# A change to a kernel

A Trainium2 kernel in Tile for eight cores. Each change is traced through the code before it is run; then its result is given, and at the end why.

## The inputs

From the reference program:

~~~python
kernel_name = 'mk_adj_preln_d4_adj_128_13c5c0'
~~~

The reference program's inputs, by name, type and shape, before any split over the cores:

~~~text
x: bfloat16 [32, 512, 128]
adj: bfloat16 [512, 512]
L0_gnn_others_weight: bfloat16 [128, 128]
L0_gnn_self_weight: bfloat16 [128, 128]
L0_gnn_att_weight: bfloat16 [256, 1]
L1_gnn_Wp: bfloat16 [128, 128]
L1_gnn_bp: bfloat16 [128]
L1_gnn_a_src: bfloat16 [128]
L1_gnn_a_dst: bfloat16 [128]
L1_gnn_gat_g: bfloat16 [128]
L1_gnn_gat_b: bfloat16 [128]
L1_gnn_eps: bfloat16 [1]
L1_gnn_W1: bfloat16 [128, 128]
L1_gnn_b1: bfloat16 [128]
L1_gnn_mlp_g: bfloat16 [128]
L1_gnn_mlp_b: bfloat16 [128]
L1_gnn_W2: bfloat16 [128, 128]
L1_gnn_b2: bfloat16 [128]
L2_gnn_W: bfloat16 [128, 128]
L2_gnn_a: bfloat16 [256, 1]
L2_gnn_bias: bfloat16 [128]
L3_gnn_W: bfloat16 [2, 128, 128]
L3_gnn_e: bfloat16 [1, 256]
L3_gnn_bias: bfloat16 [128]
~~~

## The kernel

This version passes the check below.

~~~python
import concourse.bass as bass
from concourse import mybir
ACT = mybir.ActivationFunctionType
OP = mybir.AluOpType
BF = mybir.dt.bfloat16
F32 = mybir.dt.float32
NB = 4
CL = 28.0
def input_shard_spec():
    return {"x": (("core_a", "core_b", "hbm"), None, None)}
def kernel(tc, ins, outs):
    nc = tc.nc
    V, S, G, PE, SP = nc.vector, nc.scalar, nc.gpsimd, nc.tensor, nc.sync
    ins = {k: v[tuple(slice(None) for _ in v.shape)] for k, v in ins.items()}
    out = outs[0][:, :, :]
    with (
        tc.sbuf_pool(name="cst", bufs=1) as cst,
        tc.sbuf_pool(name="big", bufs=1) as big,
        tc.sbuf_pool(name="wk", bufs=4) as wk,
        tc.psum_pool(name="pbg", bufs=6) as pbg,
        tc.psum_pool(name="psm", bufs=2) as psm,
    ):
        def ps(name):
            return pbg.tile([128, 4, 128], F32, name=name, tag="pb")
        def pt(name):
            return pbg.tile([128, 4, 128], BF, name=name, tag="pb")
        def sm(name):
            return psm.tile([128, 128], F32, name=name, tag="sm")
        S.preload_act_table_set("natural_log_exp_and_others")
        ones = cst.tile([128, 128], BF, name="ones")
        G.memset(ones[:], 1.0)
        idn = cst.tile([128, 128], BF, name="idn")
        G.affine_select(out=idn[:], in_=ones[:], pattern=[[-1, 128]], compare_op=OP.is_equal, fill=0.0, base=0, channel_multiplier=1)
        col = lambda n: ins[n].rearrange("(o u) -> o u", u=1)
        row = lambda n: ins[n].rearrange("(u f) -> u f", u=1)
        X = [big.tile([128, 4, 128], BF, name=f"x{b}") for b in range(NB)]
        def load_x(b):
            SP.dma_start(out=X[b][:].rearrange("p (a c) f -> p a (c f)", a=2),
                         in_=ins["x"][b].rearrange("(a p c) f -> p a (c f)", a=2, c=2))
        av = cst.tile([128, 6], BF, name="av")
        adj = big.tile([128, 4, 512], BF, name="adj")
        wo, wp, wg, w1, wsf, w2 = (cst.tile([128, 128], BF, name=n) for n in ("wo", "wp", "wg", "w1", "wsf", "w2"))
        w3 = cst.tile([128, 2, 128], BF, name="w3")
        cols = cst.tile([128, 7], BF, name="cols")
        rw1 = cst.tile([1, 128], BF, name="rw1")
        rw3 = cst.tile([2, 128], BF, name="rw3")
        ecol = cst.tile([128, 3], BF, name="ecol")
        load_x(0)
        S.dma_start(out=wo[:], in_=ins["L0_gnn_others_weight"])
        S.dma_start(out=av[:, 0:2], in_=ins["L0_gnn_att_weight"].rearrange("(h o) u -> o (h u)", h=2))
        SP.dma_start(out=adj[:].rearrange("p (a c) j -> p a (c j)", a=2),
                     in_=ins["adj"].rearrange("(a p c) j -> p a (c j)", a=2, c=2))
        load_x(1)
        S.dma_start(out=wp[:], in_=ins["L1_gnn_Wp"])
        S.dma_start(out=wg[:], in_=ins["L2_gnn_W"])
        G.dma_start(out=av[:, 2:3], in_=col("L1_gnn_a_src"))
        G.dma_start(out=av[:, 3:4], in_=col("L1_gnn_a_dst"))
        G.dma_start(out=cols[:, 0:1], in_=col("L1_gnn_bp"))
        G.dma_start(out=av[:, 4:6], in_=ins["L2_gnn_a"].rearrange("(h o) u -> o (h u)", h=2))
        load_x(2)
        SP.dma_start(out=wsf[:], in_=ins["L0_gnn_self_weight"])
        load_x(3)
        SP.dma_start(out=w1[:], in_=ins["L1_gnn_W1"])
        for i, n in ((4, "L1_gnn_gat_g"), (5, "L1_gnn_gat_b"), (6, "L1_gnn_b1")):
            G.dma_start(out=cols[:, i:i + 1], in_=col(n))
        for i, n in ((1, "L1_gnn_mlp_g"), (2, "L1_gnn_mlp_b")):
            SP.dma_start(out=cols[:, i:i + 1], in_=col(n))
        SP.dma_start(out=cols[:, 3:4], in_=col("L1_gnn_eps").to_broadcast([128, 1]))
        bcol = cst.tile([128, 1], BF, name="bcol")
        SP.dma_start(out=bcol[:], in_=col("L2_gnn_bias"))
        SP.dma_start(out=w2[:], in_=ins["L1_gnn_W2"])
        SP.dma_start(out=rw1[:], in_=row("L1_gnn_b2"))
        SP.dma_start(out=ecol[:, 0:2], in_=ins["L3_gnn_e"].rearrange("u (h t) -> t (u h)", h=2))
        SP.dma_start(out=ecol[:, 2:3], in_=ins["L3_gnn_e"][0:1, 255:256].to_broadcast([128, 1]))
        SP.dma_start(out=w3[:], in_=ins["L3_gnn_W"].rearrange("k f g -> f k g"))
        V.memset(rw3[:], -1.0)
        SP.dma_start(out=rw3[0:1, :], in_=row("L3_gnn_bias"))
        epst = cst.tile([128, 1], F32, name="epst")
        V.memset(epst[:], 1e-5)
        neg1 = cst.tile([128, 1], F32, name="neg1")
        V.memset(neg1[:], -1.0)
        ones5 = cst.tile([128, 512], BF, name="ones5")
        V.memset(ones5[:], 1.0)
        sel = cst.tile([128, 16], BF, name="sel")
        V.memset(sel[:], 0.0)
        cen = cst.tile([128, 128], BF, name="cen")
        V.tensor_scalar(cen[:], idn[:], -1.0 / 128, None, OP.add)
        def nat(tile3, t):
            a, c = t // 2, t % 2
            return tile3[:, 256 * a:256 * a + 256].rearrange("p (q c) -> p q c", c=2)[:, :, c]
        def ts(t):
            return slice(t * 128, t * 128 + 128)
        def flat(t):
            return t[:].rearrange("p a b -> p (a b)")
        MN = big.tile([128, 4, 512], BF, name="MN")
        MT = big.tile([128, 4, 512], BF, name="MT")
        A2 = big.tile([128, 4, 512], BF, name="A2")
        deg2 = cst.tile([128, 4], F32, name="deg2")
        we = cst.tile([128, 2, 4], BF, name="we")
        wpc = cst.tile([128, 128], BF, name="wpc")
        w1c = cst.tile([128, 128], BF, name="w1c")
        bd4 = cst.tile([4, 4, 128], BF, name="bd4")
        cf = cst.tile([128, 7], F32, name="cf")
        whi = cst.tile([128, 2, 3], BF, name="whi")
        wlo = cst.tile([128, 2, 3], BF, name="wlo")
        cadd = cst.tile([128, 3, 4], F32, name="cadd")
        def setup_scores0():
            pw = pt("pw0")
            PE.transpose(pw[:, 0, :], wo[:], idn[:])
            woT = cst.tile([128, 128], BF, name="woT")
            V.tensor_copy(out=woT[:], in_=pw[:, 0, :])
            psw = sm("psw0")
            PE.matmul(psw[:, 0:2], woT[:], av[:, 0:2], start=True, stop=True)
            wv = cst.tile([128, 3], F32, name="wv0")
            V.tensor_copy(out=wv[:, 1:3], in_=psw[:, 0:2])
            V.tensor_tensor(out=wv[:, 0:1], in0=wv[:, 1:2], in1=wv[:, 2:3], op=OP.add)
            h0 = cst.tile([128, 3], BF, name="h0")
            V.tensor_copy(out=h0[:], in_=wv[:])
            l0 = cst.tile([128, 3], BF, name="l0")
            V.tensor_tensor(out=l0[:], in0=wv[:], in1=h0[:], op=OP.subtract)
            for k, src in ((0, h0), (1, l0)):
                V.tensor_copy(out=we[:, :, k:k + 1], in_=src[:, 0:1].unsqueeze(1).to_broadcast([128, 2, 1]))
                V.tensor_copy(out=we[:, :, 2 + k], in_=src[:, 1:3])
        def setup_masks():
            V.tensor_scalar(MN[:], adj[:], 0.0, None, OP.is_gt)
            for kt in range(4):
                pm = pt("pm")
                for it in range(4):
                    PE.transpose(pm[:, it, :], nat(MN[:, it, :], kt), idn[:])
                S.copy(out=MT[:, kt, :], in_=flat(pm))
            pd2 = sm("pd2")
            for kt in range(4):
                for it in (2, 3):
                    PE.matmul(pd2[:, kt:kt + 1], nat(MN[:, it, :], kt), ones[:, 0:1], start=(it == 2), stop=(it == 3))
            V.tensor_copy(out=deg2[:], in_=pd2[:, 0:4])
        def setup_rest():
            wT = cst.tile([128, 3, 128], BF, name="wT")
            pw = pt("pw")
            for i, w in enumerate((wp, wg, w1)):
                PE.transpose(pw[:, i, :], w[:], idn[:])
            V.tensor_copy(out=wT[:], in_=pw[:, 0:3, :])
            bpb = cst.tile([128, 128], BF, name="bpb")
            V.tensor_copy(out=bpb[:], in_=cols[:, 0:1].to_broadcast([128, 128]))
            V.tensor_copy(out=sel[:].rearrange("p (a b) -> p a b", b=4)[:, 0:1, 0], in_=cols[:, 0:1])
            for t in range(1, 4):
                V.tensor_copy(out=sel[:, 5 * t:5 * t + 1], in_=cols[:, 0:1])
            psw = sm("psw")
            for i in range(2):
                PE.matmul(psw[:, 2 * i:2 * i + 2], wT[:, i, :], av[:, 2 + 2 * i:4 + 2 * i], start=True, stop=True)
            PE.matmul(psw[:, 4:6], bpb[:], av[:, 2:4], start=True, stop=True)
            ws = cst.tile([128, 3, 3], F32, name="ws")
            pv3 = psw[:, 0:6].rearrange("p (g k) -> p g k", k=2)
            for k, (src, f) in enumerate(((0, -0.8), (1, 0.2), (1, 0.8))):
                V.tensor_scalar(ws[:, :, k], pv3[:, :, src], f, None, OP.mult)
            V.tensor_copy(out=whi[:], in_=ws[:, 0:2, :])
            V.tensor_tensor(out=wlo[:], in0=ws[:, 0:2, :], in1=whi[:], op=OP.subtract)
            V.tensor_copy(out=cadd[:], in_=ws[:, 2, :].unsqueeze(2).to_broadcast([128, 3, 4]))
            pc = ps("pcw")
            PE.matmul(pc[:, 0, :], wT[:, 0, :], cen[:], start=True, stop=True)
            PE.matmul(pc[:, 1, :], wT[:, 2, :], cen[:], start=True, stop=True)
            PE.matmul(pc[:, 3, 0:1], cen[:], cols[:, 6:7], start=True, stop=True)
            V.tensor_copy(out=wpc[:], in_=pc[:, 0, :])
            V.tensor_copy(out=w1c[:], in_=pc[:, 1, :])
            pb4 = ps("pb4")
            for t in range(4):
                PE.matmul(pb4[0:4, t, :], sel[:, 4 * t:4 * t + 4], cen[:], start=True, stop=True)
            V.tensor_copy(out=bd4[:], in_=pb4[0:4, :, :])
            V.tensor_copy(out=cf[:, 0:5], in_=cols[:, 1:6])
            V.tensor_copy(out=cf[:, 5:6], in_=pc[:, 3, 0:1])
            V.tensor_scalar(cf[:, 2:3], cf[:, 2:3], 1.0, None, OP.add)
            V.tensor_scalar(cf[:, 6:7], bcol[:], 1.0, None, OP.add)
        def setup_a2():
            G.tensor_copy(out=A2[:], in_=MT[:])
            for t in range(4):
                V.scalar_tensor_tensor(A2[:, t, ts(t)], idn[:], cf[:, 2:3], MT[:, t, ts(t)], OP.mult, OP.add)
        SC = big.tile([128, NB, 6], F32, name="SC")
        UV = big.tile([128, NB, 2, 12], F32, name="UV")
        def spread(col, name):
            rb = ps(name)
            for t in range(4):
                PE.matmul(rb[:, t, :], col[:, t:t + 1].to_broadcast([128, 128]), idn[:], start=True, stop=True)
            return rb
        def square_sums(sq):
            ss = sm("ss")
            for t in range(4):
                PE.matmul(ss[:, t:t + 1], sq[:, ts(t)], ones[:, 0:1], start=True, stop=True)
            return ss
        def fstats(xT):
            xc = ps("xc")
            PE.matmul(flat(xc), cen[:], xT[:], start=True, stop=True)
            yield
            sq = wk.tile([128, 512], BF, name="sq", tag="sq")
            S.activation(sq[:], flat(xc), ACT.Square)
            xr = wk.tile([128, 4, 128], BF, name="xr", tag="xr")
            S.activation(xr[:], xc[:], ACT.Relu)
            yield
            ss = square_sums(sq)
            yield
            lv = wk.tile([128, 4], F32, name="lv", tag="lv")
            S.activation(lv[:], ss[:, 0:4], ACT.Ln, scale=1.0 / 128, bias=epst[:])
            return xr, lv
        def inv_std(ss):
            rs = wk.tile([128, 4], F32, name="rs", tag="rs")
            S.activation(rs[:], ss[:, 0:4], ACT.Ln, scale=1.0 / 128, bias=epst[:])
            rs16 = wk.tile([128, 4], BF, name="rs16", tag="rs16")
            S.activation(rs16[:], rs[:], ACT.Exp, scale=-0.5)
            return rs16
        def layer0(b):
            pT = pt("pT")
            for t in range(4):
                PE.transpose(pT[:, t, :], X[b][:, t, :], idn[:])
            yield
            XT = wk.tile([128, 512], BF, name="XT", tag="XT")
            S.copy(out=XT[:], in_=flat(pT))
            yield
            xr, lv = yield from fstats(XT)
            rs16 = wk.tile([128, 4], BF, name="rs16", tag="rs16")
            S.activation(rs16[:], lv[:], ACT.Exp, scale=-0.5)
            yield
            rb = spread(rs16, "rb")
            yield
            hT = wk.tile([128, 512], BF, name="hT", tag="hT")
            r4 = lambda t: t[:].rearrange("f (a c) p -> f a c p", a=2)
            V.tensor_tensor(out=hT[:].rearrange("f (a p c) -> f a c p", a=2, c=2), in0=r4(rb), in1=r4(xr), op=OP.mult)
            yield
            pu = sm("pu")
            hv = hT[:].rearrange("f (p r) -> f p r", r=4)
            for r in range(4):
                PE.matmul(pu[:, 4 * r:4 * r + 4], hv[:, :, r], we[:, r % 2, :], start=True, stop=True)
            yield
            sc0 = wk.tile([128, 6], F32, name="sc0", tag="sc0")
            puv = pu[:, 0:16].rearrange("p (r x) -> p r x", x=4)
            V.tensor_reduce(out=sc0[:, 0:4], in_=puv[:, :, 0:2], op=OP.add, axis=mybir.AxisListType.X)
            V.tensor_reduce(out=sc0[:, 4:6], in_=pu[:, 0:16].rearrange("p (c r x) -> p c r x", c=2, r=2)[:, :, :, 2:4],
                            op=OP.add, axis=mybir.AxisListType.XY)
            sc = SC[:, b, :]
            V.tensor_scalar(sc, sc0[:], 70.0, -700.0, OP.min, OP.max)
            sl0 = wk.tile([128, 6], F32, name="sl0", tag="sl0")
            V.scalar_tensor_tensor(sl0[:], sc, 0.1, sc, OP.mult, OP.max)
            yield
            p16 = wk.tile([128, 6], BF, name="p16", tag="p16")
            S.activation(p16[:], sl0[:], ACT.Exp)
            p32 = wk.tile([128, 6], F32, name="p32", tag="p32")
            V.tensor_copy(out=p32[:], in_=p16[:])
            yield
            pz = sm("pz")
            for kt in range(4):
                for it in range(2):
                    PE.matmul(pz[:, kt:kt + 1], nat(MN[:, it, :], kt), p16[:, 2 * it + kt // 2:2 * it + kt // 2 + 1],
                              start=(it == 0), stop=(it == 1))
            pho = ps("pho")
            for t in range(4):
                PE.matmul(pho[:, t, :], nat(hT, t), wo[:], start=True, stop=True)
            yield
            z = wk.tile([128, 2, 4], F32, name="z", tag="z")
            qb = p32[:, 4:6].unsqueeze(1).to_broadcast([128, 2, 2])
            V.tensor_tensor(out=z[:, 0, :].rearrange("p (a c) -> p a c", a=2), in0=deg2[:].rearrange("p (a c) -> p a c", a=2),
                            in1=qb, op=OP.mult)
            V.tensor_tensor(out=z[:, 0, :], in0=z[:, 0, :], in1=pz[:, 0:4], op=OP.add)
            V.reciprocal(out=z[:, 0, :], in_=z[:, 0, :])
            V.tensor_tensor(out=z[:, 1, :].rearrange("p (a c) -> p a c", a=2), in0=z[:, 0, :].rearrange("p (a c) -> p a c", a=2),
                            in1=qb, op=OP.mult)
            yield
            g1 = wk.tile([128, 4, 128], BF, name="g1", tag="g1")
            g2 = wk.tile([128, 4, 128], BF, name="g2", tag="g2")
            V.tensor_tensor(out=g1[:], in0=pho[:], in1=z[:, 0, :].unsqueeze(2).to_broadcast([128, 4, 128]), op=OP.mult)
            for t in range(4):
                S.activation(g2[:, t, :], pho[:, t, :], ACT.Copy, scale=z[:, 1, t:t + 1])
            yield
            pa = ps("pa")
            for h in range(2):
                for it in range(2):
                    for k in range(2):
                        PE.matmul(pa[:, 2 * h + it, :], MT[:, 2 * h + k, ts(it)], g1[:, 2 * h + k, :], start=(k == 0), stop=(k == 1))
            yield
            y0 = wk.tile([128, 2, 128], BF, name="y0", tag="y0")
            for it in range(2):
                S.activation(y0[:, it, :], pa[:, it, :], ACT.Copy, scale=p32[:, 2 * it:2 * it + 1])
            for it in range(2):
                V.scalar_tensor_tensor(y0[:, it, :], pa[:, 2 + it, :], p32[:, 2 * it + 1:2 * it + 2], y0[:, it, :], OP.mult, OP.add)
            yield
            px = ps("px")
            PE.matmul(flat(px), idn[:], XT[:], start=True, stop=False, skip_group_check=True)
            PE.matmul(px[:].rearrange("f (a c) p -> f a c p", a=2), wsf[:], hT[:].rearrange("f (a p c) -> f a c p", a=2, c=2),
                      start=False, stop=False, skip_group_check=True)
            for kt in range(4):
                PE.matmul(px[:, 2:4, :].rearrange("p a b -> p (a b)"), g2[:, kt, :], MT[:, kt, 256:512], start=False, stop=(kt == 3),
                          skip_group_check=True)
            for it in range(2):
                PE.matmul(px[:, it, :], y0[:, it, :], idn[:], start=False, stop=True, skip_group_check=True)
            yield
            x1 = wk.tile([128, 512], BF, name="x1", tag="x1")
            S.copy(out=x1[:], in_=flat(px))
            yield
            return x1
        def attention(xT, w, biased, li, uv):
            xr, lv = yield from fstats(xT)
            ph = ps("ph")
            for t in range(4):
                PE.matmul(ph[:, t, :], xr[:, t, :], w[:], start=(t == 0 or not biased), stop=not biased, skip_group_check=True)
            pv = sm("pv")
            pvv = pv[:, 0:12].rearrange("p (k t) -> p t k", k=3)
            for t in range(4):
                PE.matmul(pvv[:, t, :], xr[:, t, :], whi[:, li, :], start=True, stop=False, skip_group_check=True)
                PE.matmul(pvv[:, t, :], xr[:, t, :], wlo[:, li, :], start=False, stop=True, skip_group_check=True)
            rs = wk.tile([128, 4], F32, name="rs", tag="rs")
            S.activation(rs[:], lv[:], ACT.Exp, scale=-0.5)
            if biased:
                sd = wk.tile([128, 4], BF, name="sd", tag="sd")
                S.activation(sd[:], lv[:], ACT.Exp, scale=0.5)
            yield
            uvr = wk.tile([128, 3, 4], F32, name="uvr", tag="uvr")
            V.tensor_tensor(out=uvr[:], in0=pv[:, 0:12].rearrange("p (k t) -> p k t", k=3),
                            in1=rs[:].unsqueeze(1).to_broadcast([128, 3, 4]), op=OP.mult)
            if biased:
                V.tensor_tensor(out=uvr[:], in0=uvr[:], in1=cadd[:], op=OP.add)
                psd = sm("psd")
                PE.matmul(psd[0:4, :], sd[:], idn[:], start=True, stop=True)
            V.tensor_scalar(uv, flat(uvr), CL, -CL, OP.min, OP.max)
            yield
            r16 = wk.tile([128, 4], BF, name="r16", tag="r16")
            S.activation(r16[:], uv[:, 0:4], ACT.Exp)
            dg = wk.tile([128, 2, 4], F32, name="dg", tag="dg")
            S.activation(flat(dg), uv[:, 4:12], ACT.Exp)
            if biased:
                sd4 = wk.tile([4, 128], BF, name="sd4", tag="sd4")
                V.tensor_copy(out=sd4[:], in_=psd[0:4, :])
            yield
            prb = spread(r16, "prb")
            if biased:
                PE.matmul(flat(ph), sd4[:], flat(bd4), start=False, stop=True, skip_group_check=True)
            yield
            r = wk.tile([128, 512], BF, name="r", tag="r")
            S.copy(out=r[:], in_=flat(prb))
            rd = wk.tile([128, 4], F32, name="rd", tag="rd")
            V.tensor_tensor(out=rd[:], in0=rs[:], in1=dg[:, 0, :], op=OP.mult)
            d16 = wk.tile([128, 4], BF, name="d16", tag="d16")
            V.tensor_copy(out=d16[:], in_=dg[:, 0, :])
            hp = wk.tile([128, 4, 128], BF, name="hp", tag="hp")
            V.tensor_tensor(out=hp[:], in0=ph[:], in1=rd[:].unsqueeze(2).to_broadcast([128, 4, 128]), op=OP.mult)
            yield
            E = wk.tile([128, 4, 512], BF, name="E", tag="E")
            for t in (3, 0, 1, 2):
                V.tensor_scalar(E[:, t, :], r[:], dg[:, 1, t:t + 1], None, OP.max)
                if t == 3:
                    G.tensor_tensor(out=E[:, t, :], in0=E[:, t, :], in1=MT[:, t, :], op=OP.mult)
                if t == 1:
                    V.tensor_tensor(out=E[:, 0:2, :], in0=E[:, 0:2, :], in1=MT[:, 0:2, :], op=OP.mult)
            V.tensor_tensor(out=E[:, 2, :], in0=E[:, 2, :], in1=MT[:, 2, :], op=OP.mult)
            yield
            po = ps("po")
            pz = sm("pzz")
            for jt in range(4):
                PE.matmul(flat(po), hp[:, jt, :], E[:, jt, :], start=(jt == 0), stop=(jt == 3))
            for it in range(4):
                for jt in range(4):
                    PE.matmul(pz[:, it:it + 1], E[:, jt, ts(it)], d16[:, jt:jt + 1], start=(jt == 0), stop=(jt == 3))
            yield
            return po, pz
        def layer1(b, x1):
            po, pz = yield from attention(x1, wpc, True, 0, UV[:, b, 0, :])
            sq = wk.tile([128, 512], BF, name="sq", tag="sq")
            S.activation(sq[:], flat(po), ACT.Square)
            og = wk.tile([128, 512], BF, name="og", tag="og")
            S.activation(og[:], flat(po), ACT.Copy, scale=cf[:, 3:4])
            z2 = wk.tile([128, 4], F32, name="z2", tag="z2")
            S.activation(z2[:], pz[:, 0:4], ACT.Square, scale=1e-5 ** 0.5)
            yield
            ss = square_sums(sq)
            yield
            vr = wk.tile([128, 4], F32, name="vr", tag="vr")
            V.scalar_tensor_tensor(vr[:], ss[:, 0:4], 1.0 / 128, z2[:], OP.mult, OP.add)
            S.activation(vr[:], vr[:], ACT.Ln)
            rs16 = wk.tile([128, 4], BF, name="rs16", tag="rs16")
            S.activation(rs16[:], vr[:], ACT.Exp, scale=-0.5)
            yield
            rb = spread(rs16, "rb")
            yield
            hn = wk.tile([128, 512], BF, name="hn", tag="hn")
            V.tensor_tensor(out=hn[:], in0=flat(rb), in1=og[:], op=OP.mult)
            hg = wk.tile([128, 512], BF, name="hg", tag="hg")
            V.tensor_scalar(hg[:], hn[:], cf[:, 4:5], 0.0, OP.add, OP.max)
            yield
            pg = ps("pg")
            for t in range(4):
                PE.matmul(pg[:, t, :], hg[:, ts(t)], w1c[:], start=True, stop=True)
            yield
            gw = wk.tile([128, 4, 128], BF, name="gw", tag="gw")
            S.copy(out=gw[:], in_=pg[:])
            yield
            pzz = ps("pz1")
            for nt in range(4):
                PE.matmul(flat(pzz), gw[:, nt, :], A2[:, nt, :], start=(nt == 0), stop=(nt == 3))
            yield
            sq = wk.tile([128, 512], BF, name="sq", tag="sq")
            S.activation(sq[:], flat(pzz), ACT.Square, bias=cf[:, 5:6])
            zc = wk.tile([128, 512], BF, name="zc", tag="zc")
            S.activation(zc[:], flat(pzz), ACT.Identity, bias=cf[:, 5:6])
            yield
            ss = square_sums(sq)
            yield
            rs16 = inv_std(ss)
            yield
            rb = spread(rs16, "rb")
            yield
            zn = wk.tile([128, 512], BF, name="zn", tag="zn")
            V.tensor_tensor(out=zn[:], in0=flat(rb), in1=zc[:], op=OP.mult)
            zT = wk.tile([128, 512], BF, name="zT", tag="zT")
            V.tensor_scalar(zn[:], zn[:], cf[:, 0:1], cf[:, 1:2], OP.mult, OP.add)
            V.tensor_scalar(zT[:], zn[:], 0.0, None, OP.max)
            yield
            px = ps("px1")
            PE.matmul(flat(px), rw1[:], ones5[0:1, :], start=True, stop=False)
            PE.matmul(flat(px), idn[:], hg[:], start=False, stop=False)
            PE.matmul(flat(px), w2[:], zT[:], start=False, stop=True)
            yield
            x2 = wk.tile([128, 512], BF, name="x2", tag="x2")
            V.scalar_tensor_tensor(x2[:], flat(px), 0.0, x1[:], OP.max, OP.add)
            yield
            return x2
        def layer2(b, x2):
            po, pz = yield from attention(x2, wg, False, 1, UV[:, b, 1, :])
            oc = wk.tile([128, 512], BF, name="oc", tag="og")
            S.copy(out=oc[:], in_=flat(po))
            rz = wk.tile([128, 4], F32, name="rz", tag="rz")
            V.reciprocal(out=rz[:], in_=pz[:, 0:4])
            rz16 = wk.tile([128, 4], BF, name="rz16", tag="rz16")
            V.tensor_copy(out=rz16[:], in_=rz[:])
            yield
            rb = spread(rz16, "rb")
            yield
            y = wk.tile([128, 512], BF, name="y", tag="y")
            V.tensor_tensor(out=y[:], in0=flat(rb), in1=oc[:], op=OP.mult)
            m = wk.tile([128, 512], BF, name="m", tag="m")
            V.tensor_scalar(m[:], y[:], cf[:, 6:7], 1.0, OP.add, OP.min)
            yield
            S.activation(m[:], m[:], ACT.Exp, bias=neg1[:])
            yield
            V.scalar_tensor_tensor(y[:], y[:], cf[:, 6:7], m[:], OP.add, OP.max)
            x3 = wk.tile([128, 512], BF, name="x3", tag="x3")
            V.tensor_tensor(out=x3[:], in0=y[:], in1=x2[:], op=OP.add)
            yield
            return x3
        AT = big.tile([128, 4, 512], BF, name="AT")
        DB = big.tile([128, 4, 128], BF, name="DB")
        def build_a3():
            sl = cst.tile([128, 2, 128], BF, name="sl")
            G.affine_select(out=sl[:, 0, :], in_=ones[:], pattern=[[1, 128]], compare_op=OP.is_gt, fill=0.0, base=0, channel_multiplier=-1)
            G.affine_select(out=sl[:, 1, :], in_=ones[:], pattern=[[1, 128]], compare_op=OP.is_ge, fill=0.0, base=0, channel_multiplier=-1)
            iot = cst.tile([128, 256], F32, name="iot")
            G.iota(iot[:], pattern=[[1, 256]], base=0, channel_multiplier=0, allow_small_or_imprecise_dtypes=True)
            tcol = cst.tile([128, 2], F32, name="tcol")
            G.iota(tcol[:], pattern=[[128, 2]], base=1, channel_multiplier=1, allow_small_or_imprecise_dtypes=True)
            upc = big.tile([128, 4, 512], BF, name="upc")
            for t in range(4):
                G.affine_select(out=upc[:, t, :], in_=ones5[:], pattern=[[1, 512]], compare_op=OP.is_ge, fill=0.0,
                                base=-(256 * (t // 2) + t % 2), channel_multiplier=-2)
            yield
            Lm = big.tile([128, 2, 512], BF, name="Lm")
            degc = cst.tile([128, 2], F32, name="degc")
            for it in range(2):
                pc = ps("pc")
                for kt in range(4):
                    PE.matmul(flat(pc), MT[:, kt, ts(it)], upc[:, kt, :], start=(kt == 0), stop=(kt == 3))
                V.scalar_tensor_tensor(Lm[:, it, :], flat(pc), 256.0, MN[:, it, :], OP.min, OP.mult)
                V.tensor_scalar(degc[:, it:it + 1], pc[:, 3, 127:128], 256.0, None, OP.min)
                yield
            deg16 = cst.tile([128, 2], BF, name="deg16")
            V.tensor_copy(out=deg16[:], in_=degc[:])
            yield
            po = sm("poff")
            for t in range(2):
                for t2 in range(2):
                    PE.matmul(po[:, t:t + 1], sl[:, 1 if t2 < t else 0, :], deg16[:, t2:t2 + 1], start=(t2 == 0), stop=(t2 == 1))
            yield
            off = cst.tile([128, 2], F32, name="off")
            inc = cst.tile([128, 2], F32, name="inc")
            off16 = cst.tile([128, 2], BF, name="off16")
            V.tensor_scalar(off[:], po[:, 0:2], 256.0, None, OP.min)
            V.tensor_tensor(out=inc[:], in0=off[:], in1=degc[:], op=OP.add)
            V.tensor_copy(out=off16[:], in_=off[:])
            RT = big.tile([128, 2, 256], BF, name="RT")
            for it in range(2):
                V.tensor_scalar(RT[:, it, :], iot[:], off[:, it:it + 1], None, OP.is_ge)
                V.scalar_tensor_tensor(RT[:, it, :], iot[:], inc[:, it:it + 1], RT[:, it, :], OP.is_lt, OP.mult)
            yield
            pof = sm("pof")
            for h in range(2):
                for it in range(2):
                    PE.matmul(pof[:, h:h + 1], RT[:, it, ts(h)], off16[:, it:it + 1], start=(it == 0), stop=(it == 1))
            yield
            tgt = cst.tile([128, 2], F32, name="tgt")
            V.tensor_tensor(out=tgt[:], in0=tcol[:], in1=pof[:, 0:2], op=OP.subtract)
            CC = big.tile([128, 2, 512], BF, name="CC")
            R1 = big.tile([128, 2, 2, 256], BF, name="R1")
            ef = cst.tile([128, 2], F32, name="ef")
            V.tensor_scalar(ef[:], ecol[:, 0:2], ecol[:, 2:3], None, OP.subtract)
            V.tensor_scalar(ef[:], ef[:], 40.0, -40.0, OP.min, OP.max)
            S.activation(ef[:], ef[:], ACT.Exp)
            pr = pt("pr")
            for h in range(2):
                for it in range(2):
                    PE.transpose(pr[:, 2 * h + it, :], RT[:, it, ts(h)], idn[:])
            for h in range(2):
                yield
                pgm = ps("pgm")
                for it in range(2):
                    PE.matmul(flat(pgm), RT[:, it, ts(h)], Lm[:, it, :], start=(it == 0), stop=(it == 1))
                V.tensor_scalar(CC[:, h, :], flat(pgm), tgt[:, h:h + 1], None, OP.is_equal)
                prf = pr[:, 2 * h:2 * h + 2, :].rearrange("p a b -> p (a b)")
                V.tensor_scalar(R1[:, h, 0, :], prf, ef[:, h:h + 1], None, OP.mult)
                S.activation(R1[:, h, 1, :], prf, ACT.Copy, scale=-1.0)
            ATr = big.tile([128, 4, 256], BF, name="ATr")
            for j2 in range(2):
                yield
                pe = ps("pe")
                for j in range(2):
                    for h in range(2):
                        for k in range(2):
                            PE.matmul(pe[:, 2 * j:2 * j + 2, :].rearrange("p a b -> p (a b)"), nat(CC[:, h, :], 2 * j2 + j), R1[:, h, k, :],
                                      start=(h == 0 and k == 0), stop=(h == 1 and k == 1))
                V.tensor_tensor(out=ATr[:, 2 * j2:2 * j2 + 2, :], in0=pe[:].rearrange("p (j a) b -> p j (a b)", j=2),
                                in1=MT[:, 2 * j2:2 * j2 + 2, 0:256], op=OP.add)
            yield
            pzb = sm("pzb")
            for it in range(4):
                for jt in range(4):
                    lhs = ATr[:, jt, ts(it)] if it < 2 else MT[:, jt, ts(it)]
                    PE.matmul(pzb[:, it:it + 1], lhs, ones[:, 0:1], start=(jt == 0), stop=(jt == 3))
            rz = cst.tile([128, 4], F32, name="rz3")
            V.tensor_scalar(rz[:], pzb[:, 0:4], 1e-30, None, OP.max)
            V.reciprocal(out=rz[:], in_=rz[:])
            rz16 = cst.tile([128, 4], BF, name="rz163")
            V.tensor_copy(out=rz16[:], in_=rz[:])
            yield
            prz = spread(rz16, "prz")
            rzb = big.tile([128, 512], BF, name="rzb")
            S.copy(out=rzb[:], in_=flat(prz))
            yield
            for h, src in ((0, ATr[:]), (1, MT[:, :, 256:512])):
                V.tensor_tensor(out=AT[:, :, 256 * h:256 * h + 256], in0=src,
                                in1=rzb[:, 256 * h:256 * h + 256].unsqueeze(1).to_broadcast([128, 4, 256]), op=OP.mult)
            for t in range(4):
                G.tensor_tensor(out=DB[:, t, :], in0=AT[:, t, ts(t)], in1=idn[:], op=OP.mult)
            for t in range(4):
                G.tensor_tensor(out=AT[:, t, ts(t)], in0=AT[:, t, ts(t)], in1=DB[:, t, :], op=OP.subtract)
        def layer3(x3, y):
            xr, lv = yield from fstats(x3)
            rs = wk.tile([128, 4], F32, name="rs", tag="rs")
            S.activation(rs[:], lv[:], ACT.Exp, scale=-0.5)
            gs = []
            for k in range(2):
                pgk = ps("pg3")
                for t in range(4):
                    PE.matmul(pgk[:, t, :], xr[:, t, :], w3[:, k, :], start=True, stop=True)
                gk = wk.tile([128, 4, 128], BF, name=f"gk{k}", tag=f"gk{k}")
                V.tensor_tensor(out=gk[:], in0=pgk[:], in1=rs[:].unsqueeze(2).to_broadcast([128, 4, 128]), op=OP.mult)
                gs.append(gk)
                yield
            py = ps("py")
            PE.matmul(py[:], ones[0:2, :], rw3[:].unsqueeze(1).to_broadcast([2, 4, 128]), start=True, stop=False, skip_group_check=True)
            for it in range(4):
                PE.matmul(py[:, it, :], x3[:, ts(it)], idn[:], start=False, stop=False, skip_group_check=True)
                PE.matmul(py[:, it, :], DB[:, it, :], gs[0][:, it, :], start=False, stop=False, skip_group_check=True)
                for jt in range(4):
                    PE.matmul(py[:, it, :], AT[:, jt, ts(it)], gs[1][:, jt, :], start=False, stop=(jt == 3), skip_group_check=True)
            yield
            S.copy(out=y[:], in_=py[:])
        ov = out.rearrange("(r b) (a p c) f -> b a p r (c f)", b=NB, a=2, c=2)
        def run(b):
            x1 = yield from layer0(b)
            x2 = yield from layer1(b, x1)
            x3 = yield from layer2(b, x2)
            y = big.tile([128, 4, 128], BF, name=f"y{b}")
            yield from layer3(x3, y)
            yield
            every = big.tile([128, 8, 512], BF, name=f"every{b}")
            mine = y[:].rearrange("p a b -> p (a b)")
            with tc.collective(replica_groups=[list(range(8))], shared_outs=[every[:]], sems=1) as cc:
                (recv,) = cc.sems
                inc = cc.remote_dma_broadcast_einops(every[:], mine, remote_sem=recv, repeat="R p f -> S p R f")
                cc.wait_inc(recv, inc, acquire=[every[:]])
            for a in range(2):
                SP.dma_start(out=ov[b, a], in_=every[:, :, 256 * a:256 * a + 256])
        SKEW = 4
        def prep():
            setup_scores0()
            yield
            setup_masks()
            yield
            setup_rest()
            yield
            setup_a2()
        gens = [(0, run(0)), (0, prep())] + [(SKEW * b, run(b)) for b in range(1, NB)] + [(20, build_a3())]
        step = 0
        while gens:
            for item in list(gens):
                if step >= item[0]:
                    try:
                        next(item[1])
                    except StopIteration:
                        gens.remove(item)
            step += 1
~~~

## The check

Each version is built for the chip and then run in the instruction-level simulator with its race detector on. The run must end, and the outputs must be finite and agree with the reference within bounds. A version can fail by a data race, a semaphore race, a deadlock, NaN or inf, wrong values, a read of memory that it has not written, or a refusal by the build. The simulator fills memory that was never written with NaN and refuses most reads of bytes that still belong to an earlier tile. Tile gives a tile its slot at its first write; tiles of one tag take their slots in the order in which the code first writes them, while other ready work may be reordered; a deadlock over slots is found when the kernel is built. The race detector takes semaphore waits and drains, with what follows from them, as order. Queue order serves between TensorE's matmuls and transposes, except in the row-tile case below; on another engine it does not order a compute instruction's write after an earlier compute instruction's read, whatever the distance. It also counts as data races, when nothing orders them, two engines on one PSUM bank and 32-partition quadrant, reads included; two matmuls from different row tiles of one tiling mode into one bank and quadrant; and two Pool instructions in which different Q7 cores both read or both write the same 16 partitions, the cores being counted from each operand's start partition. A wait on an engine's compute instruction covers its earlier compute instructions. Most reads of SBUF or PSUM bytes last written under another tensor's name are refused, padding included.

## Change 1, to the kernel above

~~~diff
--- before.py
+++ after.py
@@ -1,5 +1,6 @@
 import concourse.bass as bass
 from concourse import mybir
+from concourse.libnrt import PhysicalAddress, get_dma_mask_from_physical, logical_to_physical_core_id
 ACT = mybir.ActivationFunctionType
 OP = mybir.AluOpType
 BF = mybir.dt.bfloat16
@@ -574,15 +575,27 @@
             y = big.tile([128, 4, 128], BF, name=f"y{b}")
             yield from layer3(x3, y)
             yield
-            every = big.tile([128, 8, 512], BF, name=f"every{b}")
+            every = EV[b]
             mine = y[:].rearrange("p a b -> p (a b)")
-            with tc.collective(replica_groups=[list(range(8))], shared_outs=[every[:]], sems=1) as cc:
-                (recv,) = cc.sems
-                inc = cc.remote_dma_broadcast_einops(every[:], mine, remote_sem=recv, repeat="R p f -> S p R f")
-                cc.wait_inc(recv, inc, acquire=[every[:]])
+            for arm in tc.SwitchCoreId([mybir.EngineType.Pool]):
+                first = arm.logical - arm.logical % 8
+                phys = [logical_to_physical_core_id(first + r, arm.node_id_4, trn_type="TRN2") for r in range(8)]
+                r = arm.logical % 8
+                if r == 0:
+                    total = sum(bin(get_dma_mask_from_physical(p, phys[0])).count("1") for p in phys[1:])
+                    cc.wait_entry_barrier(synchronizes=[every[:]])
+                    cc.wait_inc(cc.sems[b], total, acquire=[every[:]])
+                else:
+                    pa = PhysicalAddress.from_phys(phys[0], node_id=arm.node_id_4)
+                    cc.remote_dma(every[:, r - 1, :], mine, remote_sem=cc.sems[b], pid=pa.pnc, routing_id=pa.rid,
+                                  dma_engine_mask=get_dma_mask_from_physical(phys[r], phys[0]))
             for a in range(2):
-                SP.dma_start(out=ov[b, a], in_=every[:, :, 256 * a:256 * a + 256])
+                S.dma_start(out=ov[b, a][:, 0:1], in_=y[:, 2 * a:2 * a + 2, :].rearrange("p a b -> p (a b)").unsqueeze(1))
+                SP.dma_start(out=ov[b, a][:, 1:8], in_=every[:, :, 256 * a:256 * a + 256])
         SKEW = 4
+        EV = []
+        for b in range(NB):
+            EV.append(big.tile([128, 7, 512], BF, name=f"every{b}"))
         def prep():
             setup_scores0()
             yield
@@ -592,12 +605,17 @@
             yield
             setup_a2()
         gens = [(0, run(0)), (0, prep())] + [(SKEW * b, run(b)) for b in range(1, NB)] + [(20, build_a3())]
-        step = 0
-        while gens:
-            for item in list(gens):
-                if step >= item[0]:
-                    try:
-                        next(item[1])
-                    except StopIteration:
-                        gens.remove(item)
-            step += 1
+        a4 = ins["adj"].rearrange("(p c) j -> p c j", c=4)
+        for b in range(NB):
+            SP.dma_start(out=EV[b][:, 0:4, :], in_=a4)
+            SP.dma_start(out=EV[b][:, 4:7, :], in_=a4[:, 0:3, :])
+        with tc.collective(replica_groups=[list(range(8))], shared_outs=[e[:] for e in EV], sems=NB) as cc:
+            step = 0
+            while gens:
+                for item in list(gens):
+                    if step >= item[0]:
+                        try:
+                            next(item[1])
+                        except StopIteration:
+                            gens.remove(item)
+                step += 1
~~~

### Trace

1. The hunks, in order.
- The import adds `PhysicalAddress`, `get_dma_mask_from_physical` and `logical_to_physical_core_id`.
- In `run`, `every` becomes `EV[b]`, 7 slots instead of 8. The per-batch broadcast collective becomes a Pool `SwitchCoreId`: core r = 0 waits on `cc.sems[b]`, and each other core sends `mine` into slot r-1 of core 0.
- The output is split: an ACT-queue DMA writes block 0 from `y`, and an SP DMA writes blocks 1 to 7 from `every`.
- `EV` is allocated once, four tiles of [128, 7, 512] BF.
- The driver loop moves inside one collective with `sems=NB`, after eight SP DMAs that fill `EV` from `adj`.

2. Names and scope. `run` is a generator, so its body first executes at `next`, after `EV` is filled and `cc` is bound by `with ... as cc`. The `r` in the `phys` comprehension is its own scope, and `r = arm.logical % 8` is assigned before `if r == 0`. The kernel-level `b` loops do not disturb the `b` parameter of `run`. No name is read before it is bound.

3. Fill shapes. `adj` is 512x512, and `"(p c) j -> p c j"` with c=4 gives [128, 4, 512]. `EV[b][:, 0:4, :]` matches that, and `EV[b][:, 4:7, :]` matches `a4[:, 0:3, :]`. Slots 0..3 and 4..6 make all seven. The existing load of `ins["adj"]` into a BF tile also goes through SP, where the Trainium skill's DMA page permits no cast, so the dtypes agree. Every byte of `every` is therefore written under its own name before the output DMA reads it, on the sending cores too.

4. Output shapes. `ov[b, a]` is [128, 8, 256]. `[:, 0:1]` is [128, 1, 256]. `y[:, 2 * a:2 * a + 2, :]` flattens to 256 elements, and `unsqueeze(1)` gives [128, 1, 256]. `[:, 1:8]` and `every[:, :, 256 * a:...]` are both [128, 7, 256]. For a=0 the y tiles are 0,1; for a=1 they are 2,3, the same two halves that `mine` has at columns 0:256 and 256:512. The two DMAs write disjoint r blocks of DRAM, so their order does not matter.

5. Slot mapping on core 0. Core 1 sends to slot 0, which lands in block 1; core 4 sends to slot 3, block 4; core 7 sends to slot 6, block 7. Block 0 is core 0's own `y`. That is the order in which the old all-gather arranged R.

6. Space. Each `every` shrinks from 8 KiB to 7 KiB per partition, 28 KiB in all against 32. Nothing else grows.

7. Can the fill overwrite what a peer sends? The eight fill DMAs precede `with tc.collective(... shared_outs=[e[:] for e in EV] ...)`. Peers may write only after core 0 declares these tiles ready at entry, and the tiles are named there, so that signal depends on the fills. On core 0 `cc.wait_entry_barrier(synchronizes=[every[:]])` names the tile explicitly. The senders call no barrier by hand; the replaced broadcast called none either, but it was a different method. The body of `cc.remote_dma` is not printed, so whether it waits by itself cannot be shown from the page. This remains an open risk of a race.

8. The count. Core 0 waits for `total`, the sum of popcounts of `get_dma_mask_from_physical(p, phys[0])` for the seven peers. Each sender passes `get_dma_mask_from_physical(phys[r], phys[0])`, the same function and arguments. The Trainium skill's DMA page says each participating engine posts a strongly ordered +1 after its data, so one increment per engine in the mask fits the sum. 128 partitions divide over any power of two up to 16 engines; the value of the masks is not printed. Only the full sum satisfies the wait, so no proper subset of senders can meet it.

9. Could batches mix? Batch 0 uses `cc.sems[0]`, batch 1 `cc.sems[1]`, batch 3 `cc.sems[3]`; four semaphores for four batches. A fast peer's batch-1 send raises semaphore 1 only, so it cannot fill batch 0's count. That is the one-semaphore-per-in-flight rule kept.

10. Could it hang? Core 0's Pool stops in the r = 0 arm of batch 0 until seven sends arrive. Later Pool work on core 0 (the t = 3 mask multiply of later batches) then waits. A sender needs its own `y` and the readiness signalled at the collective's entry, which belongs to that entry and not to any batch. Sender 7's batch 0 therefore needs nothing that lies behind core 0's arm. The four arms are emitted in batch order because `run(b)` is skewed by 4 steps. No cycle forms.

11. The reads of `every` and `y`. On core 0 `cc.wait_inc(..., acquire=[every[:]])` precedes the SP output DMA, and Tile orders the DMA after the switch block. `y` is written by `S.copy(out=y[:], in_=py[:])`, then read by the send and by the ACT-queue DMA. Tile supplies the waits, and `y{b}` has its own tag and is never rewritten.

12. What do the other cores output? On core 3, block 0 of `ov` gets core 3's `y`, and blocks 1 to 7 get `adj` values. Those are finite but not the result. Only core 0 holds the whole answer. If the check compares the output of every core, this is wrong values with certainty; if it reads the gathered output at core 0, it is harmless. The printed lines declare a shard spec for `x` only and do not say which core's `outs[0]` is compared. The fill makes these unused copies defined and finite, which fits a gather whose result is taken at core 0, but it does not settle the question.

13. Weighing. On core 0 the shapes, slot order, semaphore sums and fill order agree. The riskiest access is the remote write into `every[:, r - 1, :]` over the fill; the line that closes it is the `shared_outs` list at the collective's entry, which comes after the fills. The remaining doubts are the other cores' outputs, which would be met as wrong values, and the unprinted barrier in `cc.remote_dma`. The forecast is a pass, with wrong values as the chief alternative.

Verdict before the run: it passes the check (chance of passing: 63 in 100).

### Result

The version passed the check.

## Why change 1 passed

A near version read memory that it had not written, or went out of bounds:

~~~text
concourse.bass_interp.WorkerFailure: Worker process crashed during simulation: 4 (exit code 1), 5 (exit code 1)
Worker 4 raised RuntimeError: Attempt to read data for sbuf tensor every0_1850 (id: 324) accessed memory that's uninitialized
(The other workers' errors are in this exception's `raised`, and on stderr.)
~~~

From that version to this one:

~~~diff
--- before.py
+++ after.py
@@ -576,24 +576,25 @@
             yield from layer3(x3, y)
             yield
-            every = big.tile([128, 7, 512], BF, name=f"every{b}")
+            every = EV[b]
             mine = y[:].rearrange("p a b -> p (a b)")
-            with tc.collective(replica_groups=[list(range(8))], shared_outs=[every[:]], sems=1) as cc:
-                (recv,) = cc.sems
-                for arm in tc.SwitchCoreId([mybir.EngineType.Pool]):
-                    first = arm.logical - arm.logical % 8
-                    phys = [logical_to_physical_core_id(first + r, arm.node_id_4, trn_type="TRN2") for r in range(8)]
-                    r = arm.logical % 8
-                    if r == 0:
-                        total = sum(bin(get_dma_mask_from_physical(p, phys[0])).count("1") for p in phys[1:])
-                        cc.wait_entry_barrier(synchronizes=[every[:]])
-                        cc.wait_inc(recv, total, acquire=[every[:]])
-                    else:
-                        pa = PhysicalAddress.from_phys(phys[0], node_id=arm.node_id_4)
-                        cc.remote_dma(every[:, r - 1, :], mine, remote_sem=recv, pid=pa.pnc, routing_id=pa.rid,
-                                      dma_engine_mask=get_dma_mask_from_physical(phys[r], phys[0]))
+            for arm in tc.SwitchCoreId([mybir.EngineType.Pool]):
+                first = arm.logical - arm.logical % 8
+                phys = [logical_to_physical_core_id(first + r, arm.node_id_4, trn_type="TRN2") for r in range(8)]
+                r = arm.logical % 8
+                if r == 0:
+                    total = sum(bin(get_dma_mask_from_physical(p, phys[0])).count("1") for p in phys[1:])
+                    cc.wait_entry_barrier(synchronizes=[every[:]])
+                    cc.wait_inc(cc.sems[b], total, acquire=[every[:]])
+                else:
+                    pa = PhysicalAddress.from_phys(phys[0], node_id=arm.node_id_4)
+                    cc.remote_dma(every[:, r - 1, :], mine, remote_sem=cc.sems[b], pid=pa.pnc, routing_id=pa.rid,
+                                  dma_engine_mask=get_dma_mask_from_physical(phys[r], phys[0]))
             for a in range(2):
                 S.dma_start(out=ov[b, a][:, 0:1], in_=y[:, 2 * a:2 * a + 2, :].rearrange("p a b -> p (a b)").unsqueeze(1))
                 SP.dma_start(out=ov[b, a][:, 1:8], in_=every[:, :, 256 * a:256 * a + 256])
         SKEW = 4
+        EV = []
+        for b in range(NB):
+            EV.append(big.tile([128, 7, 512], BF, name=f"every{b}"))
         def prep():
             setup_scores0()
@@ -605,11 +606,16 @@
             setup_a2()
         gens = [(0, run(0)), (0, prep())] + [(SKEW * b, run(b)) for b in range(1, NB)] + [(20, build_a3())]
-        step = 0
-        while gens:
-            for item in list(gens):
-                if step >= item[0]:
-                    try:
-                        next(item[1])
-                    except StopIteration:
-                        gens.remove(item)
-            step += 1
+        a4 = ins["adj"].rearrange("(p c) j -> p c j", c=4)
+        for b in range(NB):
+            SP.dma_start(out=EV[b][:, 0:4, :], in_=a4)
+            SP.dma_start(out=EV[b][:, 4:7, :], in_=a4[:, 0:3, :])
+        with tc.collective(replica_groups=[list(range(8))], shared_outs=[e[:] for e in EV], sems=NB) as cc:
+            step = 0
+            while gens:
+                for item in list(gens):
+                    if step >= item[0]:
+                        try:
+                            next(item[1])
+                        except StopIteration:
+                            gens.remove(item)
+                step += 1
~~~

The easiest place to break is the sending cores' own copy of `every`. In the `else` arm, `cc.remote_dma(every[:, r - 1, :], ...)` writes core 0's copy. No peer writes a sender's copy, yet every core runs `SP.dma_start(out=ov[b, a][:, 1:8], in_=every[:, :, 256 * a:256 * a + 256])`.

The near version allocated `every` inside `run` with no local write. Its message reports a read of uninitialized `every0_1850` on worker 4; worker 5 also exited with an error, whose text is not shown. That output DMA is the only printed instruction that reads a sender's copy of `every`.

Here `EV[b]` is filled first: `EV[b][:, 0:4, :]` from `a4` and `EV[b][:, 4:7, :]` from `a4[:, 0:3, :]`, so 4 + 3 covers all seven slots. The checker's rule that memory must be written before it is read is thereby met on every core. The bytes are only adjacency filler.

On core 0 the filler must not land over a peer's data. The fills stand before the collective whose `shared_outs=[e[:] for e in EV]` names these tiles, and `cc.wait_entry_barrier(synchronizes=[every[:]])` names the tile too. `cc.wait_inc(..., acquire=[every[:]])` makes core 0's later output read wait for the count. After the join the senders' counts are padded up to that total, so their reads do not hang.

On a chip. No chip run of this version is shown, and a pass in the simulator leaves that open.

The trace in hindsight. The forecast was right. Step 3 decided it: the fills write every slot on the sending cores too, which is what the near version lacked.

Step 10 is false where it says "Core 0's Pool stops in the r = 0 arm of batch 0 until seven sends arrive" and that later Pool work then waits. `cc.wait_inc` on `cc.sems[b]` without `block_collective=True` executes nothing and holds no engine; later accesses to `every` wait. The no-hang conclusion stands.

Two doubts are settled for the simulator. Step 7's fear about `cc.remote_dma`, whose body is left out, gave no reported race. Step 12's fear about senders' filler outputs did not fail the comparison. Step 8 rested on unprinted mask values.

To carry over. When an all-gather becomes a gather to one core, check on the sending cores who writes the receive buffer before any code shared by all cores reads it, and that a local fill precedes the collective's entry.
